# A change to a kernel

A Trainium2 kernel in raw Bass. Each change is traced through the code before it is run; then its result is given, and at the end why.

## The inputs

From the reference program:

~~~python
kernel_name = 'mk_gnn_preln_d4_gnn_r8_75f967'
~~~

The reference program's inputs, by name, type and shape:

~~~text
x: float32 [12500, 128]
src: int32 [200000]
dst: int32 [200000]
edge_attr_16: float32 [200000, 16]
edge_attr_6: float32 [200000, 6]
edge_type_8: int32 [200000]
L0_gnn_Wq: float32 [128, 128]
L0_gnn_bq: float32 [128]
L0_gnn_Wk: float32 [128, 128]
L0_gnn_bk: float32 [128]
L0_gnn_Wv: float32 [128, 128]
L0_gnn_bv: float32 [128]
L0_gnn_Ws: float32 [128, 128]
L0_gnn_bs: float32 [128]
L0_gnn_Wg: float32 [384, 1]
L0_gnn_bg: float32 [1]
L0_gnn_gamma: float32 [128]
L0_gnn_beta: float32 [128]
L0_gnn_alpha: float32 []
L1_gnn_weight: float32 [8, 128, 128]
L1_gnn_self_weight: float32 [128, 128]
L2_gnn_W_edge: float32 [16, 128]
L2_gnn_b_edge: float32 [128]
L2_gnn_W1: float32 [128, 256]
L2_gnn_b1: float32 [256]
L2_gnn_gamma: float32 [256]
L2_gnn_beta: float32 [256]
L2_gnn_W2: float32 [256, 128]
L2_gnn_b2: float32 [128]
L3_gnn_W: float32 [128, 128]
L3_gnn_b: float32 [128]
L3_gnn_We: float32 [6, 128]
L3_gnn_be: float32 [128]
~~~

## The kernel

This version passes the check below. Parts that the changes do not touch are left out, as marked.

~~~python
from contextlib import ExitStack
import numpy as np
import concourse.bass as bass
from concourse import mybir
from concourse.alu_op_type import AluOpType as ALU
P = 128
F = 128
N = 12500
E = 200000
R = 8
H = 4
D = F // H
D1 = D + 1
HD = H * D1
W = -(-N // P)
NP = W * P
ET = -(-E // P)
LAST = N - (W - 1) * P
GT = 4
RING = 8
NREC = 4
RG = 4
BT = RG * GT
TILES = -(-(ET * P + W * (P - 1)) // P)
GROUPS = -(-TILES // BT) * RG
NT = GROUPS * GT
BLOCKS = NT // BT
CH = 32
CHUNKS = -(-ET // CH)
MOVES = -(-ET // BT)
C7 = 7
G4 = 4
WIN4 = [(w, min(G4, W - w)) for w in range(0, W, G4)]
IDX, IDX8, LOC, TYP, ONE, ATT = range(6)
# ... lines 35 to 40 stand in the diff
AX = mybir.AxisListType.X
SIDES = ("dst", "src")
FAR = {"dst": "src", "src": "dst"}
COLS = {"dst": CD, "src": CS}
def wide(ap, n):
    return ap.unsqueeze(2).to_broadcast([ap.shape[0], ap.shape[1], n])
def over(ap, m):
    return ap.unsqueeze(1).to_broadcast([ap.shape[0], m, ap.shape[1]])
def row_of(ap):
    return ap.rearrange("(a n) -> a n", a=1)
def windows_of(e, win, first, n):
    return e.bass.values_load_multi_w_load_instructions(win[0:1, first:first + n], engines=[e.engine],
# ... lines 53 to 56 left out
def build_program(nc, a, out):
    ctx = ExitStack()
    with ctx:
        k = Kernel()
        k.nc, k.a, k.out = nc, a, out
        k.sem = lambda name: ctx.enter_context(nc.semaphore(name))
        k.sb = lambda name, shape, dt=F32: ctx.enter_context(nc.sbuf_tensor(name, shape, dt))
# ... lines 64 to 71 left out
        k.banks = ctx.enter_context(nc.psum_tensor("banks", [P, 8, 512], F32))
        k.psum = [k.banks[:, i, :] for i in range(8)]
        k.totals = k.banks[:, 0:2, :].rearrange("p b n -> p (b n)")[:, 0:(W + 1) * R].rearrange("p (w r) -> p w r", r=R)
        k.win = {"dst": k.sb("win_dst", [1, NT], I32), "src": k.sb("win_src", [1, NT], I32)}
        k.row_src = k.sb("row_src", [P, ET], I32)
        k.s_rec = [k.sem(f"s_rec{i}") for i in range(NREC)]
        k.rec_base = 0
        k.s_ring = [k.sem(f"s_ring{i}") for i in range(RING)]
        k.ring_base = 0
        k.s_store = [k.sem(f"s_store{i}") for i in range(4)]
        k.store_base = [0] * 4
        k.s_mark, k.s_product, k.s_sum = k.sem("s_mark"), k.sem("s_product"), k.sem("s_sum")
        k.s_weigh, k.s_flat, k.s_look, k.s_turn = (k.sem(f"s_{n}") for n in ("weigh", "flat", "look", "turn"))
        k.passes = k.relations = 0
        k.s_var, k.s_std, k.s_norm, k.s_h = (k.sem(f"s_{n}") for n in ("var", "std", "norm", "h"))
        k.s_chain = k.sem("s_chain")
        k.chain = 0
        k.norms = k.rows = 0
        constants(k)
        sort_edges(k)
        k.acc_flat = k.sb("acc", [P, (W + 1) * (F + 17)])
        part = lambda n: k.acc_flat[:, 0:(W + 1) * n].rearrange("p (w n) -> p w n", n=n)
        k.acc, k.acc17, k.acc7 = part(F), part(F + 17), part(F + 7)
# ... lines 95 to 99 left out
        attention_to_relation(k)
        relation_pass(k, "dst")
        relation_pass(k, "src")
        gine_tables(k)
        sum_pass(k, "src", k.acc17, 17)
        gine_end(k)
        sum_pass(k, "dst", k.acc7, 7)
        edge_conv_end(k)
def scratch(k, ctx, phase):
    return lambda name, shape, dt=F32: ctx.enter_context(k.nc.sbuf_tensor(f"{name}_{phase}", shape, dt))
def constants(k):
    k.col_i = k.sb("col_i", [P, P], I32)
# ... lines 112 to 121 stand in the diff
        e.memset(k.ident[:, :], 0.0).then_inc(s_made, 1)
        e.wait_ge(s_made, 3)
        e.affine_select(out=k.ident[:, :], in_=k.ident[:, :], compare_op=ALU.not_equal, fill=1.0, base=0,
# ... lines 125 to 139 stand in the diff
    for j in range(CHUNKS):
        yield "dst", j
        if j < first:
            continue
        for m in range(CHUNKS * (j - first) // span, CHUNKS * (j + 1 - first) // span):
            yield "src", m
        for w in range(done, W * (j + 1 - first) // span):
            yield "window", w
        done = W * (j + 1 - first) // span
def chunk(j):
    return j % 2, j * CH, min(CH, ET - j * CH)
def scattered(j):
    return 16 * sum(chunk(i)[2] for i in range(j % 2, j + 1, 2))
def sort_edges(k):
    a = k.a
    with ExitStack() as ctx:
        sb = scratch(k, ctx, "sort")
        typ_i = sb("typ_i", [P, ET], I32)
        typ = sb("typ", [P, ET])
        node = {s: sb(f"node_{s}", [P, ET], I32) for s in SIDES}
        idx8 = {s: sb(f"idx8_{s}", [P, ET], I32) for s in SIDES}
        loc = {s: sb(f"loc_{s}", [P, ET]) for s in SIDES}
        row = {"dst": sb("row_dst", [P, ET], I32), "src": k.row_src}
        tmp_i = sb("tmp_i", [P, ET], I32)
# ... lines 164 to 169 left out
        tiles_i = sb("tiles_i", [P, W], I32)
        tiles = sb("tiles", [P, W])
        ends = sb("ends", [P, W])
        base = sb("base", [P, W])
        end_col = sb("end_col", [W, 1])
        step_i = sb("step_i", [W, NT], I32)
        passed = sb("passed", [W, NT])
        blank = {s: sb(f"blank_{s}", [P, BT, COLS[s]]) for s in SIDES}
# ... lines 178 to 188 left out
        s_in, s_w4 = k.sem("s_in"), k.sem("s_w4")
        s_blank, s_fill, s_steps, s_staged1 = k.sem("s_blank"), {s: k.sem(f"s_fill_{s}") for s in SIDES}, k.sem("s_steps"), k.sem("s_stage_ones")
        s_rank, s_total, s_ends, s_passed = k.sem("s_rank"), k.sem("s_total"), k.sem("s_ends"), k.sem("s_passed")
        s_att = {s: [k.sem(f"s_att_{s}{i}") for i in range(2)] for s in SIDES}
        s_staged = {s: k.sem(f"s_staged_{s}") for s in SIDES}
        s_out = {s: [k.sem(f"s_out_{s}{i}") for i in range(2)] for s in SIDES}
        s_x = [k.sem(f"s_x{i}") for i in range(2)]
        s_ht, s_tr, s_mm, s_qv, s_kept = (k.sem(f"s_{n}") for n in ("ht", "tr", "mm", "qv", "kept"))
        s_kstore = [k.sem(f"s_kstore{i}") for i in range(4)]
# ... lines 198 to 202 left out
        at = {}
        chunks = W // C7
        def ranks(e):
# ... lines 206 to 208 left out
            for i, s in enumerate(SIDES):
                e.wait_ge(s_rank, n)
                e.tensor_scalar(tmp_i[:, :], node[s][:, :], 7, None, ALU.arith_shift_right).then_inc(s_rank, 1)
# ... lines 212 to 214 left out
                e.tensor_scalar(tmp_i[:, :], node[s][:, :], P - 1, None, ALU.bitwise_and).then_inc(s_rank, 1)
                e.wait_ge(s_rank, n + 3)
                e.tensor_copy(loc[s][:, :], tmp_i[:, :]).then_inc(s_rank, 1)
                e.scalar_tensor_tensor(out=idx8[s][:, :], in0=node[FAR[s]][:, :], scalar=float(R), in1=typ_i[:, :],
                                       op0=ALU.mult, op1=ALU.add).then_inc(s_rank, 1)
# ... lines 220 to 240 left out
                e.tensor_tensor(base[:, :], ends[:, :], tiles[:, :], ALU.subtract).then_inc(s_rank, 1)
                e.wait_ge(s_rank, n + 6)
                e.tensor_scalar(base[:, :], base[:, :], float(P), -1.0, ALU.mult, ALU.add).then_inc(s_rank, 1)
                e.wait_ge(s_rank, n + 7)
                e.tensor_tensor(base[:, :], base[:, :], pb[:, 0:W], ALU.add).then_inc(s_rank, 1)
                n += 8
                e.wait_ge(s_rank, n)
                for w in range(W):
# ... lines 249 to 253 left out
                    e.tensor_tensor_scan(rank[:, b, :], hit[:, b, :], hit[:, b, :], base[:, w:w + 1], ALU.add, ALU.bypass).then_inc(s_rank, 1)
# ... lines 255 to 264 left out
                e.scalar_tensor_tensor(out=row[s][:, :], in0=row[s][:, :], scalar=float(NT), in1=tmp_i[:, :],
                                       op0=ALU.mult, op1=ALU.add).then_inc(s_rank, 1)
# ... lines 267 to 275 left out
                for c in range(0, NT, 512):
                    m = min(512, NT - c)
                    e.wait_ge(s_passed, n - at["passed", s] + 1 + i * -(-NT // 512))
# ... lines 279 to 297 left out
        def tensor(e):
            for i, s in enumerate(SIDES):
                e.wait_ge(s_rank, at["count", s])
                e.matmul(pt[:, 0:W], k.ones[:, :], count[:, :], start=True, stop=True)
                e.matmul(pb[:, 0:W], k.before[:, :], count[:, :], start=True, stop=True).then_inc(s_total, 1)
                e.wait_ge(s_rank, at["row", s])
                e.transpose(pt[0:W, 0:P], ends[:, :], k.ident[:, :]).then_inc(s_ends, 1)
                for j, c in enumerate(range(0, NT, 512)):
                    m = min(512, NT - c)
                    e.wait_ge(s_rank, at["passed", s] + j)
                    e.matmul(ps[0:1, 0:m], k.ones[0:W, 0:1], passed[:, c:c + m], start=True, stop=True).then_inc(s_passed, 1)
            e.wait_ge(s_rank, at["windows", "src"])
            for w in range(W):
                b, s = w % 2, w % 4
                e.wait_ge(k.s_h, w + 1)
                if w >= 2:
                    e.wait_ge(s_ht, w - 1)
                e.transpose(k.psum[b][:, 0:P], h[:, b, :], k.ident[:, :]).then_inc(s_tr, 1)
                bank = k.psum[2 + s]
                if not w:
                    e.wait_ge(s_w4, 8 * 16)
                if w >= 4:
                    e.wait_ge(s_qv, w - 3)
                    e.wait_ge(s_kept, w - 3)
                e.wait_ge(s_ht, w + 1)
                e.matmul(bank[:, :], ht[:, b, :], w4[:, :, :].rearrange("p a f -> p (a f)"), start=True, stop=False)
                e.matmul(bank[:, :], k.ones[0:1, :], b4[:, :, :].rearrange("p a f -> p (a f)"), start=False, stop=True).then_inc(s_mm, 1)
        def staged(e, s, j):
            b, c, n = chunk(j)
            if j == 0:
                e.wait_ge(s_staged1, 2)
                e.wait_ge(s_rank, at["row", s])
# ... lines 330 to 337 left out
            e.copy(to[:, b, 0:n, ATT:], att[s][:, b, 0:n, :]).then_inc(s_staged[s], 1)
        def scalar(e):
            for kind, j in sort_steps():
# ... lines 341 to 350 left out
                e.activation(h[:, b, :], xin[:, c % 2, i, :], ACT.Relu, bias=moments[:, c % 2, i, 0:1],
                             scale=moments[:, c % 2, i, 1:2]).then_inc(k.s_h, 1)
# ... lines 353 to 355 left out
                e.copy(ht[:, b, :], k.psum[b][:, 0:P]).then_inc(s_ht, 1)
# ... lines 357 to 361 left out
                e.copy(kept[:, s, F:2 * F], bank[:, 3 * F:4 * F]).then_inc(s_kept, 1)
        def gpsimd(e):
            for i, s in enumerate(SIDES):
                e.memset(blank[s][:, :, :], 0.0).then_inc(s_blank, 1)
                e.wait_ge(s_blank, 2 * i + 1)
                e.memset(blank[s][:, :, LOC:LOC + 1], -1.0).then_inc(s_blank, 1)
            e.iota(step_i[:, :], [[1, NT]], base=0, channel_multiplier=0).then_inc(s_steps, 1)
# ... lines 369 to 383 left out
        def sync(e):
            e.dma_start(node["src"][:, :], a["src"].rearrange("(p t) -> p t", p=P)).then_inc(s_in, 16)
            e.dma_start(node["dst"][:, :], a["dst"].rearrange("(p t) -> p t", p=P)).then_inc(s_in, 16)
# ... lines 387 to 390 left out
            for i, s in enumerate(SIDES):
                e.wait_ge(s_blank, 2 * i + 2)
                for b in range(BLOCKS):
                    e.dma_start(k.rec[s][:, b * BT:(b + 1) * BT, :], blank[s][:, :, :]).then_inc(s_fill[s], 16)
# ... lines 395 to 428 left out
def normalize(k, e, x, stats, moments, n, c):
# ... lines 430 to 440 left out
    e.scalar_tensor_tensor(out=moments[:, 0:n, 0], in0=moments[:, 0:n, 0], scalar=-1.0, in1=moments[:, 0:n, 1],
                           op0=ALU.mult, op1=ALU.mult).then_inc(k.s_norm, 1)
# ... lines 443 to 445 left out
class Stream:
    def __init__(self, k, s, recs, far=None):
        self.k, self.rec, self.recs, self.far = k, k.rec[s], recs, far
        self.rec_base, self.ring_base = k.rec_base, k.ring_base
    def load(self, e, c):
        e.dma_start(self.recs[:, c % NREC, :, :], self.rec[:, c * BT:(c + 1) * BT, :]).then_inc(self.k.s_rec[c % NREC], 16)
    def loaded(self, g):
        c = g // RG
        return self.k.s_rec[c % NREC], self.rec_base + 16 * (c // NREC + 1)
    def gather(self, e, g, table, column):
        for t in range(GT):
            index = self.rows(g, column, column + 1)[:, t, :].bitcast(I32)
# ... lines 458 to 461 left out
    def rows(self, g, lo, hi):
        t = g % RG * GT
        return self.recs[:, g // RG % NREC, t:t + GT, lo:hi]
    def close(self):
        self.k.rec_base += 16 * (BLOCKS // NREC)
        if self.far is not None:
            self.k.ring_base += 16 * GT * (GROUPS // RING)
assert BLOCKS % NREC == 0 and GROUPS % RING == 0
def steps(leads):
    for step in range(-max(leads), GROUPS):
        yield [step + lead if 0 <= step + lead < GROUPS else None for lead in leads]
def attention_pass(k):
    keys, acc, col = k.x, k.sums, k.col
    top = k.sb("top", [P, W + 1, H])
    with ExitStack() as ctx:
        sb = scratch(k, ctx, "att")
        st = Stream(k, "dst", sb("recs", [P, NREC, BT, CD]), sb("far", [P, RING, GT, 2 * F]))
# ... lines 479 to 490 stand in the diff
        drop = sb("drop", [P, 4, GT, H])
        over_top = sb("over_top", [P, 2, GT * H])
        mix = sb("mix", [P, 2, GT, HD + R])
        mixed = [mix[:, b, :, 0:HD].rearrange("p t (h d) -> p t h d", h=H) for b in (0, 1)]
        away = sb("away", [P, GT, P], BF16)
        moved = sb("moved", [P, NREC, BT, CS])
        sums = [k.psum[t // 2][:, t % 2 * (HD + R):(t % 2 + 1) * (HD + R)] for t in range(GT)]
# ... lines 498 to 517 stand in the diff
                    e.wait_ge(s_sum, 2 * GT * (c - NREC + 1) * RG)
                st.load(e, c)
                if c < MOVES:
                    b, n = c % NREC, columns(c)
                    if c >= NREC:
                        e.wait_ge(s_placed[b], placed(c - NREC))
                    e.dma_start(moved[:, b, 0:n, :], k.raw_src[:, c * BT:c * BT + n, :]).then_inc(s_moved[b], 16)
            e.wait_ge(s_keys, 16)
        def gpsimd(e):
# ... lines 527 to 532 stand in the diff
                if g >= RING:
                    e.wait_ge(s_mix, g - RING + 1)
                st.gather(e, g, k.table_qv, IDX)
                c, first = g // RG, g % RG * GT
                if c >= MOVES:
                    continue
                b = c % NREC
                if first == 0:
                    e.wait_ge(s_moved[b], 16 * (c // NREC + 1))
                for i in range(first, min(first + GT, columns(c))):
                    t = c * BT + i
                    e.indirect_dma_start(out=flat_src, out_offset=bass.IndirectOffsetOnAxis(ap=k.row_src[:, t:t + 1], axis=0),
                                         in_=moved[:, b, i, :], in_offset=None).then_inc(s_placed[b], 16)
# ... lines 546 to 552 stand in the diff
                        e.wait_ge(s_hot, g5)
# ... lines 554 to 564 stand in the diff
                        e.wait_ge(s_product, g5 - 7)
                    e.activation(hot[:, g5 % 8, :, :], away[:, :, :], ACT.Relu, bias=k.ones[:, 0:1], scale=-1.0).then_inc(s_hot, 1)
                if g1 is not None:
                    e.wait_ge(s_hot, g1 + 1)
                    if g1 >= 2:
                        e.wait_ge(s_product, g1 - 1)
                    e.copy(hot_f[:, g1 % 2, :, :], hot[:, g1 % 8, :, :]).then_inc(s_widen, 1)
                    e.wait_ge(s_below, g1 + 1)
                    e.activation(mixed[g1 % 2][:, :, :, D], over_top[:, g1 % 2, :].rearrange("p (t h) -> p t h", t=GT),
                                 ACT.Exp).then_inc(s_weight, 1)
                    e.wait_ge(s_top, (GT + 2) * (g1 + 1))
# ... lines 576 to 603 stand in the diff
                    if g4 >= 1:
                        e.wait_ge(s_score, 4 * (g4 - 1) + 1)
                    for t in range(GT):
                        i = e.matmul(key_rows[:, t, :], hot_t[:, g4 % 4, t, :], keys[:, bass.ds(at[t], 1), :].rearrange("p a f -> p (a f)"),
                                     start=True, stop=True)
                    i.then_inc(s_key, 1)
                if g2 is not None:
                    spreads(g2, 0)
# ... lines 612 to 617 stand in the diff
                        i = e.matmul(top_rows[:, t * H:(t + 1) * H], hot_t[:, g1 % 4, t, :], new_top[:, g1 % 2, t, :], start=True, stop=True)
                    i.then_inc(s_top_row, 1)
                if g2 is not None:
                    spreads(g2, 1)
                if g5 is not None:
                    e.wait_ge(s_hot, g5 + 1)
                    if g5 >= 4:
# ... lines 625 to 633 stand in the diff
                    if g1 >= 1:
                        e.wait_ge(s_sum, 2 * GT * g1)
                    for t in range(GT):
                        i = e.matmul(sums[t], hot_f[:, g1 % 2, t, :], mix[:, g1 % 2, t, :], start=True, stop=True)
# ... lines 638 to 644 stand in the diff
                    e.wait_ge(s_reduce, 2 * (g + 1))
                    if g >= 2:
                        e.wait_ge(s_fade, g - 1)
                mine = top[:, bass.ds(at[g][t], 1), :].rearrange("p a h -> p (a h)")
                if g or t:
                    e.wait_ge(s_top, (GT + 2) * g + t)
                e.tensor_tensor(old_top[:, g % 2, t, :], mine, mine, ALU.max)
                e.tensor_tensor(mine, mine, tile_top[:, g % 2, t, :], ALU.max).then_inc(s_top, 1)
            def fade_sum(g, t):
                if t == 0:
                    at[g] = windows_of(e, win, g * GT, GT)
                    e.wait_ge(s_fade, g + 1)
                mine = acc[:, bass.ds(at[g][t], 1), 0:HD].rearrange("p a (h d) -> p (a h) d", h=H)
                if g or t:
                    e.wait_ge(s_sum, 2 * GT * g + 2 * t)
                e.tensor_tensor(mine, mine, wide(drop[:, g % 4, t, :], D1), ALU.mult).then_inc(s_sum, 1)
            def gather_up(g, t):
                if t == 0:
                    e.wait_ge(s_product, g + 1)
                mine = acc[:, bass.ds(at[g][t], 1), :].rearrange("p a c -> p (a c)")
                e.wait_ge(s_sum, 2 * GT * g + 2 * t + 1)
                e.tensor_tensor(mine, mine, sums[t], ALU.add).then_inc(s_sum, 1)
            def tile_tops(g, half):
                e.wait_ge(s_spread, 2 * g + half + 1)
                t = 2 * half
# ... lines 670 to 675 stand in the diff
                    fade_sum(g0, 0)
                if g1 is not None:
                    running_top(g1, 1)
                if g3 is not None:
                    e.wait_ge(s_score, 4 * g3 + 1)
                    e.tensor_reduce(score[:, g3 % 4, :], qk[:, :, :].rearrange("p t (h d) -> p (t h) d", h=H), AX, ALU.add).then_inc(s_score, 1)
                if g1 is not None:
                    running_top(g1, 2)
                if g0 is not None:
                    gather_up(g0, 0)
                if g1 is not None:
                    running_top(g1, 3)
                if g0 is not None:
                    fade_sum(g0, 1)
                if g1 is not None:
                    e.wait_ge(s_top, (GT + 2) * g1 + GT)
# ... lines 692 to 700 stand in the diff
                    e.wait_ge(s_top, (GT + 2) * g1 + GT + 1)
# ... lines 702 to 708 stand in the diff
                    e.wait_ge(s_top_row, g1 + 1)
                    e.tensor_tensor(over_top[:, g1 % 2, :], score[:, g1 % 4, :], top_rows, ALU.subtract).then_inc(s_below, 1)
                if g0 is not None:
                    gather_up(g0, 2)
                if g2 is not None:
                    tile_tops(g2, 0)
                if g0 is not None:
                    fade_sum(g0, 3)
                if g1 is not None:
                    if g1 >= 2:
                        e.wait_ge(s_product, g1 - 1)
                    e.tensor_tensor(mix[:, g1 % 2, :, HD:], over(col[:, 0:R], GT), st.rows(g1, TYP, TYP + 1).to_broadcast([P, GT, R]), ALU.is_equal)
                    e.wait_ge(s_weight, g1 + 1)
                    e.tensor_tensor(mixed[g1 % 2][:, :, :, 0:D], st.far[:, g1 % RING, :, F:2 * F].rearrange("p t (h d) -> p t h d", h=H),
                                    mixed[g1 % 2][:, :, :, D:D1].to_broadcast([P, GT, H, D]), ALU.mult).then_inc(s_mix, 1)
                if g0 is not None:
                    gather_up(g0, 3)
                if g2 is not None:
                    tile_tops(g2, 1)
                if g4 is not None:
                    e.wait_ge(s_key, g4 + 1)
                    e.wait_ge(*st.gathered(g4))
                    if g4 >= 1:
                        e.wait_ge(s_score, 4 * (g4 - 1) + 2)
                    e.tensor_tensor(qk[:, :, :], st.far[:, g4 % RING, :, 0:F], key_rows, ALU.mult).then_inc(s_score, 1)
# ... lines 734 to 739 left out
        st.close()
def count_edges(k):
    with ExitStack() as ctx:
        sb = scratch(k, ctx, "count")
        st = Stream(k, "src", sb("recs", [P, NREC, BT, CS]))
        zero = sb("zero", [P, 512], BF16)
        hot = sb("hot", [P, NREC, BT, P], BF16)
        kind = sb("kind", [P, NREC, BT, R], BF16)
        s_zero, s_marked, s_counted, s_total = (k.sem(f"s_c_{n}") for n in ("zero", "marked", "counted", "total"))
        def sync(e):
            for c in range(BLOCKS):
                if c >= NREC:
                    e.wait_ge(s_counted, c - NREC + 1)
                st.load(e, c)
        def vector(e):
            e.memset(zero[:, :], 0.0).then_inc(s_zero, 1)
            for c in range(BLOCKS):
                b = c % NREC
                e.wait_ge(*st.loaded(c * RG))
                if c >= NREC:
                    e.wait_ge(s_counted, c - NREC + 1)
# ... lines 761 to 766 left out
        def tensor(e):
            e.wait_ge(s_zero, 1)
            for i in range(2):
                e.matmul(k.psum[i], zero[:, 0:P], zero[:, :], start=True, stop=True)
            for c in range(BLOCKS):
                at = windows_of(e, k.win["src"], c * BT, BT)
                e.wait_ge(s_marked, 2 * (c + 1))
                for t in range(BT):
                    i = e.matmul(k.totals[:, bass.ds(at[t], 1), :].rearrange("p a r -> p (a r)"), hot[:, c % NREC, t, :],
                                 kind[:, c % NREC, t, :], start=False, stop=True, skip_group_check=True)
                i.then_inc(s_counted, 1)
# ... lines 778 to 782 left out
def attention_to_relation(k):
    a = k.a
    with ExitStack() as ctx:
        sb = scratch(k, ctx, "rel_tables")
# ... lines 787 to 801 left out
        s_par, s_rest, s_z, s_gate, s_used = (k.sem(f"s_r_{n}") for n in ("par", "rest", "z", "gate", "used"))
        s_skip = [k.sem(f"s_r_skip{i}") for i in range(2)]
        s_tr, s_ht, s_mm, s_lo, s_hi, s_own = (k.sem(f"s_r_{n}") for n in ("tr", "ht", "mm", "lo", "hi", "own"))
# ... lines 805 to 815 left out
        def attention_end(e):
            chained(e.tensor_tensor(w_skip[:, :], wg[:, 0, :], wg[:, 2, :], ALU.add))
            chained(e.tensor_tensor(w_agg[:, :], wg[:, 1, :], wg[:, 2, :], ALU.subtract))
            for c in range(chunks):
# ... lines 820 to 841 left out
                e.tensor_tensor(tmp[:, :, :], s, agg[:, :, :], ALU.subtract).then_inc(s_used, 1)
# ... lines 843 to 872 left out
        base = k.rows
        def vector(e):
# ... lines 875 to 886 left out
            def norm_rows(c):
                follow(e)
                if c >= 1:
                    e.wait_ge(k.s_h, base + (c - 1) * C7)
# ... lines 891 to 894 left out
            for w in range(W):
# ... lines 896 to 901 left out
                e.tensor_copy(xw[:, s, 0:4 * F], k.psum[2 + b]).then_inc(s_lo, 1)
                e.tensor_copy(k.acc[:, w, :], k.psum[6 + b][:, 0:F]).then_inc(s_own, 1)
                next(end, None)
            e.wait_ge(s_own, W)
            e.memset(k.acc[:, W, :], 0.0).then_inc(s_own, 1)
        def scalar(e):
            def gate(c):
                e.wait_ge(s_z, c + 1)
                e.activation(z[:, c % 2, :], z[:, c % 2, :], ACT.Sigmoid, bias=bg[:, :]).then_inc(s_gate, 1)
            def rows_of(w):
                (c, i), b = divmod(w, C7), w % 2
                if i == 0:
                    deviation(k, e, moments[:, c % 2, :, 1], turns["rows", c])
                    e.wait_ge(k.s_norm, turns["rows", c] + 1)
                if w >= 2:
                    e.wait_ge(s_tr, w - 1)
                e.activation(h[:, b, :], k.x[:, w, :], ACT.Relu, bias=moments[:, c % 2, i, 0:1],
                             scale=moments[:, c % 2, i, 1:2]).then_inc(k.s_h, 1)
            def turned(w):
# ... lines 921 to 923 left out
                e.copy(ht[:, w % 2, :], k.psum[w % 2][:, 0:P]).then_inc(s_ht, 1)
# ... lines 925 to 939 left out
            for w in range(W):
# ... lines 941 to 948 left out
                e.copy(xw[:, s, 4 * F:8 * F], k.psum[4 + b]).then_inc(s_hi, 1)
                ended(1)
        def tensor(e):
            def turn(w):
                e.wait_ge(k.s_h, base + w + 1)
                if w >= 2:
                    e.wait_ge(s_ht, w - 1)
                e.transpose(k.psum[w % 2][:, 0:P], h[:, w % 2, :], k.ident[:, :]).then_inc(s_tr, 1)
            turn(0)
            for w in range(W):
                b = w % 2
                if w + 1 < W:
                    turn(w + 1)
                if not w:
                    e.wait_ge(s_rest, 32)
                e.wait_ge(s_ht, w + 1)
                if w >= 2:
                    e.wait_ge(s_lo, w - 1)
                e.matmul(k.psum[2 + b], ht[:, b, :], wr[:, 0:4, :].rearrange("p r f -> p (r f)"), start=True, stop=True)
                if w >= 2:
                    e.wait_ge(s_hi, w - 1)
                e.matmul(k.psum[4 + b], ht[:, b, :], wr[:, 4:8, :].rearrange("p r f -> p (r f)"), start=True, stop=True)
                if w >= 2:
                    e.wait_ge(s_own, w - 1)
                e.matmul(k.psum[6 + b][:, 0:F], ht[:, b, :], ws[:, :], start=True, stop=True).then_inc(s_mm, 1)
        def sync(e):
            e.dma_start(k.x[:, 0:W, :], a["x"].rearrange("(w p) f -> p w f", p=P)).then_inc(s_par, 16)
            e.dma_start(wg[:, :, :].rearrange("p a f -> p (a f)"), a["L0_gnn_Wg"].rearrange("n a -> a n").to_broadcast([P, 3 * F])).then_inc(s_par, 16)
# ... lines 977 to 989 left out
            for w in range(W):
                e.wait_ge(s_lo, w + 1)
                e.wait_ge(s_hi, w + 1)
# ... lines 993 to 1006 left out
def relation_pass(k, side):
    with ExitStack() as ctx:
        sb = scratch(k, ctx, f"rel_{side}")
        st = Stream(k, side, sb("recs", [P, NREC, BT, COLS[side]]), sb("far", [P, RING, GT, F]))
        win, acc = k.win[side], k.acc
        hot = sb("hot", [P, 4, GT, P], BF16)
# ... lines 1013 to 1017 left out
        turned = [k.psum[i][:, 0:256].bitcast(BF16).rearrange("p (t n) -> p t n", t=GT) for i in (0, 1)]
# ... lines 1019 to 1021 left out
        def sync(e):
            for c in range(BLOCKS):
                if c >= NREC:
                    e.wait_ge(k.s_mark, p0 + (c - NREC + 1) * RG)
                    e.wait_ge(*st.gathered((c - NREC + 1) * RG - 1))
                st.load(e, c)
        def gpsimd(e):
            for g in range(GROUPS):
                if g % RG == 0:
                    e.wait_ge(*st.loaded(g))
# ... lines 1032 to 1040 left out
        def tensor(e):
            for g3, g2, g0 in steps((3, 2, 0)):
                if g0 is not None:
                    e.wait_ge(k.s_weigh, 3 * (q0 + g0 + 1))
                    e.wait_ge(*st.gathered(g0))
                    if g0 >= 4:
                        e.wait_ge(k.s_sum, GT * (p0 + g0 - 3))
                    for t in range(GT):
                        i = e.matmul(sums[g0 % 4][:, t, :], hot_s[:, g0 % 4, t, :], st.far[:, g0 % RING, t, :], start=True, stop=True)
                    i.then_inc(k.s_product, 1)
                if g2 is not None:
                    at = windows_of(e, win, g2 * GT, GT)
                    e.wait_ge(k.s_flat, q0 + g2 + 1)
                    if g2 >= 2:
                        e.wait_ge(k.s_weigh, 3 * (q0 + g2 - 2) + 1)
                    for t in range(GT):
                        i = e.matmul(shares[g2 % 2][:, t, :], hot_t[:, g2 % 4, t, :], k.inverse[:, bass.ds(at[t], 1), :].rearrange("p a r -> p (a r)"),
                                     start=True, stop=True)
                    i.then_inc(k.s_look, 1)
                if g3 is not None:
                    e.wait_ge(k.s_mark, p0 + g3 + 1)
                    if g3 >= 2:
                        e.wait_ge(k.s_flat, q0 + g3 - 1)
                    for t in range(GT):
                        i = e.transpose(turned[g3 % 2][:, t, :], hot[:, g3 % 4, t, :], k.ident_b[:, :])
                    i.then_inc(k.s_turn, 1)
        def vector(e):
            for g3, g1, g0 in steps((3, 1, 0)):
# ... lines 1069 to 1086 left out
                if g0 is not None:
                    at = windows_of(e, win, g0 * GT, GT)
# ... lines 1089 to 1107 left out
def gine_tables(k):
    with ExitStack() as ctx:
        sb = scratch(k, ctx, "gine_tables")
        h, stats, moments = sb("h", [P, 2, C7, F]), sb("stats", [P, 2, C7, 6]), sb("moments", [P, 2, C7, 2])
        s_add, s_copy, s_out = k.sem("s_g_add"), k.sem("s_g_copy"), [k.sem(f"s_g_out{i}") for i in range(2)]
        rows = k.table_h.rearrange("(w p) f -> p w f", p=P)
        chunks, norms, h0 = W // C7, k.norms, k.rows
        def vector(e):
            for c in range(chunks):
                mine = k.x[:, c * C7:(c + 1) * C7, :]
# ... lines 1118 to 1150 left out
def sum_pass(k, side, acc, extra):
    n_all = F + extra
    with ExitStack() as ctx:
        sb = scratch(k, ctx, f"sum_{side}")
        st = Stream(k, side, sb("recs", [P, NREC, BT, COLS[side]]), sb("far", [P, RING, GT, F]))
        hot = sb("hot", [P, RING, GT, P])
        win, p0 = k.win[side], k.passes * GROUPS
        def bank(g, t):
            at = t % 2 * n_all
# ... lines 1160 to 1172 left out
        def tensor(e):
            for g in range(GROUPS):
                e.wait_ge(k.s_mark, p0 + g + 1)
                e.wait_ge(*st.gathered(g))
                if g >= 4:
                    e.wait_ge(k.s_sum, GT * (p0 + g - 3))
                b = g % RING
                for t in range(GT):
                    e.matmul(bank(g, t)[:, 0:F], hot[:, b, t, :], st.far[:, b, t, :], start=True, stop=True)
                    i = e.matmul(bank(g, t)[:, F:n_all], hot[:, b, t, :], st.rows(g, ONE, ONE + extra)[:, t, :], start=True, stop=True)
                i.then_inc(k.s_product, 1)
        def vector(e):
            for g3, g0 in steps((3, 0)):
# ... lines 1186 to 1191 left out
                if g0 is not None:
                    at = windows_of(e, win, g0 * GT, GT)
# ... lines 1194 to 1207 left out
def gine_end(k):
    a = k.a
    with ExitStack() as ctx:
        sb = scratch(k, ctx, "gine_end")
# ... lines 1212 to 1226 left out
        rows = k.table_h.rearrange("(w p) f -> p w f", p=P)
# ... lines 1228 to 1258 left out
        def tensor(e):
            e.wait_ge(s_par, 8 * 16)
            for j, (w0, n) in enumerate(WIN4):
                b, m = j % 2, n * P
                if j >= 2:
                    e.wait_ge(s_et, j - 1)
                for i in range(n):
                    t = e.transpose(k.psum[b][0:17, i * P:(i + 1) * P], k.acc17[:, w0 + i, F:F + 17], k.ident[:, :])
                t.then_inc(s_etr, 1)
                if j >= 2:
                    e.wait_ge(s_aggt, j - 1)
                e.wait_ge(s_et, j + 1)
                for i in range(n):
                    e.matmul(k.psum[2 + b][:, i * P:(i + 1) * P], k.acc17[:, w0 + i, 0:F], k.ident[:, :], start=True, stop=False)
                    t = e.matmul(k.psum[2 + b][:, i * P:(i + 1) * P], wc[:, :], et[:, b, i * P:(i + 1) * P], start=False, stop=True)
                t.then_inc(s_agg, 1)
                e.wait_ge(s_aggt, j + 1)
                if j >= 2:
                    e.wait_ge(s_hid, 2 * (j - 1))
                for c in range(2):
                    t = e.matmul(k.psum[4 + 2 * b + c][:, 0:m], w1[:, c * F:(c + 1) * F], aggt[:, b, 0:m], start=True, stop=True)
                t.then_inc(s_hp, 1)
            for j, (w0, n) in enumerate(WIN4):
                b = j % 2
                e.wait_ge(s_warm, 2 * (j + 1))
                if j >= 2:
                    e.wait_ge(s_x, j - 1)
                for i in range(n):
                    for c in range(2):
                        e.matmul(k.psum[b][:, i * P:(i + 1) * P], warm[:, b, c, i * P:(i + 1) * P], w2[:, c, :], start=(c == 0), stop=False)
                    t = e.matmul(k.psum[b][:, i * P:(i + 1) * P], k.ones[0:1, :], b2[:, :], start=False, stop=True)
                t.then_inc(s_mlp, 1)
# ... lines 1291 to 1362 left out
def edge_conv_end(k):
    a = k.a
    with ExitStack() as ctx:
        sb = scratch(k, ctx, "conv_end")
# ... lines 1367 to 1369 left out
        rows = sb("rows", [P, 2, G4, F])
        s_par, s_bias, s_etr, s_et, s_agg, s_aggt, s_lin, s_sum = (k.sem(f"s_v_{n}") for n in ("par", "bias", "etr", "et", "agg", "aggt", "lin", "sum"))
# ... lines 1372 to 1383 left out
        def tensor(e):
            for j, (w0, n) in enumerate(WIN4):
                b = j % 2
                if j >= 2:
                    e.wait_ge(s_et, j - 1)
                for i in range(n):
                    t = e.transpose(k.psum[b][0:7, i * P:(i + 1) * P], k.acc7[:, w0 + i, F:F + 7], k.ident[:, :])
                t.then_inc(s_etr, 1)
                if j >= 2:
                    e.wait_ge(s_aggt, j - 1)
                for i in range(n):
                    t = e.transpose(k.psum[2 + b][:, i * P:(i + 1) * P], k.acc7[:, w0 + i, 0:F], k.ident[:, :])
                t.then_inc(s_agg, 1)
                if j == 0:
                    e.wait_ge(s_par, 4 * 16)
                    e.wait_ge(s_bias, 1)
                e.wait_ge(s_et, j + 1)
                e.wait_ge(s_aggt, j + 1)
                if j >= 2:
                    e.wait_ge(s_sum, j - 1)
                for i in range(n):
                    e.matmul(k.psum[4 + b][:, i * P:(i + 1) * P], aggt[:, b, i * P:(i + 1) * P], w3[:, :], start=True, stop=False)
                    t = e.matmul(k.psum[4 + b][:, i * P:(i + 1) * P], et[:, b, i * P:(i + 1) * P], wc[:, :], start=False, stop=True)
                t.then_inc(s_lin, 1)
# ... lines 1408 to 1453 left out
~~~

## The check

Each version is built for the chip and then run in the instruction-level simulator with its race detector on. The run must end, and the outputs must be finite and agree with the reference within bounds. A version can fail by a data race, a semaphore race, a deadlock, NaN or inf, wrong values, a read of memory that it has not written, or a refusal by the build. The simulator fills memory that was never written with NaN and refuses most reads of bytes that still belong to an earlier tile. The race detector takes semaphore waits and drains, with what follows from them, as order. Queue order serves between TensorE's matmuls and transposes, except in the row-tile case below; on another engine it does not order a compute instruction's write after an earlier compute instruction's read, whatever the distance. It also counts as data races, when nothing orders them, two engines on one PSUM bank and 32-partition quadrant, reads included; two matmuls from different row tiles of one tiling mode into one bank and quadrant; and two Pool instructions in which different Q7 cores both read or both write the same 16 partitions, the cores being counted from each operand's start partition. A wait on an engine's compute instruction covers its earlier compute instructions. Most reads of SBUF or PSUM bytes last written under another tensor's name are refused, padding included.

## Change 1, to the kernel above

~~~diff
--- before.py
+++ after.py
@@ -35,6 +35,9 @@
 CD = ATT + 6
 CS = ATT + 16
 NONE = -1.0e30
+FAR_OFF = 2.0 ** 100
+PK = 16
+PKG = GT * PK
 EPS = 1e-5
 F32, BF16, I32, I16 = mybir.dt.float32, mybir.dt.bfloat16, mybir.dt.int32, mybir.dt.int16
 ACT = mybir.ActivationFunctionType
@@ -112,10 +115,22 @@
     k.col = k.sb("col", [P, P])
     k.ident = k.sb("ident", [P, P])
     k.ident_b = k.sb("ident_b", [P, P], BF16)
-    k.none4 = k.sb("none4", [P, H, P], BF16)
     k.ones = k.sb("ones", [P, P])
     k.before = k.sb("before", [P, P])
-    s_made, s_cast = k.sem("s_made"), k.sem("s_cast")
+    k.pick_score = k.sb("pick_score", [PKG, GT, P], BF16)
+    k.pick_place = k.sb("pick_place", [PKG, GT, P], BF16)
+    k.of_head = k.sb("of_head", [PKG, H])
+    s_made, s_cast, s_turned = k.sem("s_made"), k.sem("s_cast"), k.sem("s_const_turned")
+    ctx = ExitStack()
+    sb = scratch(k, ctx, "const")
+    node_i = sb("node_i", [P, 1], I32)
+    node = sb("node", [P, 1])
+    square = sb("square", [P, 1])
+    high = sb("high", [P, 1], BF16)
+    picks = sb("picks", [P, 3, GT, GT, PK], BF16)
+    flat = [picks[:, i, :, :, :].rearrange("p a t c -> p (a t c)") for i in range(3)]
+    diagonal = PKG + PK
+    turned = [k.psum[i][:, 0:256].bitcast(BF16).rearrange("p (t n) -> p t n", t=GT) for i in range(3)]
     def gpsimd(e):
         e.iota(k.col_i[:, :], [[1, P]], base=0, channel_multiplier=0).then_inc(s_made, 1)
         e.memset(k.ones[:, :], 1.0).then_inc(s_made, 1)
@@ -125,15 +140,46 @@
                         pattern=[[-1, P]], channel_multiplier=1).then_inc(s_made, 1)
         e.affine_select(out=k.before[:, :], in_=k.ones[:, :], compare_op=ALU.is_ge, fill=0.0, base=-1,
                         pattern=[[1, P]], channel_multiplier=-1).then_inc(s_made, 1)
+        e.iota(node_i[:, :], [[0, 1]], base=0, channel_multiplier=1).then_inc(s_made, 1)
+        e.memset(picks[:, :, :, :, :], 0.0).then_inc(s_made, 1)
     def vector(e):
-        e.wait_ge(s_made, 5)
+        e.wait_ge(s_made, 7)
         e.tensor_copy(k.col[:, :], k.col_i[:, :]).then_inc(s_cast, 1)
         e.tensor_copy(k.ident_b[:, :], k.ident[:, :]).then_inc(s_cast, 1)
-        e.wait_ge(s_cast, 2)
-        e.tensor_scalar(k.none4[:, :, :], over(k.ident_b[:, :], H), NONE, None, ALU.mult).then_inc(s_cast, 1)
+        e.tensor_copy(node[:, :], node_i[:, :]).then_inc(s_cast, 1)
+        e.wait_ge(s_cast, 3)
+        e.tensor_tensor(square[:, :], node[:, :], node[:, :], ALU.mult).then_inc(s_cast, 1)
+        e.wait_ge(s_cast, 4)
+        e.tensor_copy(high[:, :], square[:, :]).then_inc(s_cast, 1)
+        e.wait_ge(s_cast, 5)
+        e.tensor_tensor(square[:, :], square[:, :], high[:, :], ALU.subtract).then_inc(s_cast, 1)
+        e.wait_ge(s_cast, 6)
+        for t in range(GT):
+            at = t * diagonal
+            e.memset(flat[0][:, at:at + 2 * H], 1.0)
+            e.tensor_scalar(flat[1][:, at + 8:at + 9], node[:, :], 2 * FAR_OFF, None, ALU.mult)
+            e.memset(flat[1][:, at + 9:at + 11], -FAR_OFF)
+            e.tensor_scalar(flat[1][:, at + 11:at + 12], high[:, :], -FAR_OFF, None, ALU.mult)
+            e.tensor_scalar(flat[1][:, at + 12:at + 13], square[:, :], -FAR_OFF, None, ALU.mult)
+        for h in range(H):
+            e.memset(picks[:, 2, h, :, h:h + 1], 1.0)
+            e.memset(picks[:, 2, h, :, H + h:H + h + 1], 1.0)
+        e.memset(picks[:, 2, :, :, 2 * H:], 1.0).then_inc(s_cast, 1)
+        e.wait_ge(s_turned, 3)
+        e.tensor_copy(k.pick_score[:, :, :], turned[0][0:PKG, :, :])
+        e.tensor_copy(k.pick_place[:, :, :], turned[1][0:PKG, :, :])
+        e.tensor_copy(k.of_head[:, :], turned[2][0:PKG, :, 0])
+    def tensor(e):
+        e.wait_ge(s_cast, 7)
+        for i in range(3):
+            for t in range(GT):
+                m = e.transpose(turned[i][0:PKG, t, :], flat[i][:, t * PKG:(t + 1) * PKG], k.ident_b[:, :])
+            m.then_inc(s_turned, 1)
     with k.nc.Block() as block:
         block.gpsimd(gpsimd)
         block.vector(vector)
+        block.tensor(tensor)
+    ctx.close()
 def sort_steps():
     first, done = CHUNKS * 3 // 10, 0
     span = CHUNKS - first
@@ -479,12 +525,12 @@
         win = k.win["dst"]
         hot = sb("hot", [P, 8, GT, P], BF16)
         hot_f = sb("hot_f", [P, 2, GT, P])
-        cold = sb("cold", [P, 2, GT, P], BF16)
         hot_t = sb("hot_t", [P, 4, GT, P])
         qk = sb("qk", [P, GT, F])
         score = sb("score", [P, 4, GT * H])
-        s_hi = sb("s_hi", [P, 2, GT * H], BF16)
-        s_lo = sb("s_lo", [P, 2, GT * H], BF16)
+        packed = sb("packed", [P, NREC, BT, PK], BF16)
+        square = sb("square", [P, 2, BT])
+        rows = sb("rows", [PKG, 2, H, P], BF16)
         tile_top = sb("tile_top", [P, 2, GT, H])
         old_top = sb("old_top", [P, 2, GT, H])
         new_top = sb("new_top", [P, 2, GT, H])
@@ -498,20 +544,26 @@
         key_rows = k.psum[2][:, :].rearrange("p (t f) -> p t f", t=GT)
         turned = k.psum[3][:, 0:256].bitcast(BF16).rearrange("p (t n) -> p t n", t=GT)
         top_rows = k.psum[3][:, 256:256 + GT * H]
+        packed_t = k.psum[3][0:PKG, 320:320 + P // 2].bitcast(BF16)
         spread = k.banks[:, 4:4 + GT, :]
         flat_src = k.rec["src"].rearrange("p t c -> (p t) c")
-        names = ("hot", "chill", "widen", "weight", "fade", "turned", "key", "spread", "top_row", "turn", "mixed_sum", "tops", "acc",
+        names = ("hot", "place", "pack_t", "rows", "widen", "weight", "fade", "turned", "key", "spread", "top_row", "turn", "mixed_sum", "tops", "acc",
                  "score", "below", "reduce", "mix", "away", "clear", "keys")
-        s_hot, s_chill, s_widen, s_weight, s_fade, s_flat, s_key, s_spread, s_top_row, s_turn, s_product, s_top, s_sum, \
+        s_hot, s_place, s_pack_t, s_rows, s_widen, s_weight, s_fade, s_flat, s_key, s_spread, s_top_row, s_turn, s_product, s_top, s_sum, \
             s_score, s_below, s_reduce, s_mix, s_away, s_clear, s_keys = (k.sem(f"s_a_{n}") for n in names)
         s_moved = [k.sem(f"s_moved{i}") for i in range(NREC)]
         s_placed = [k.sem(f"s_placed{i}") for i in range(NREC)]
+        def parts(g, lo, hi):
+            t = g % RG * GT
+            return packed[:, g // RG % NREC, t:t + GT, lo:hi]
         def columns(c):
             return min(BT, ET - c * BT)
+        def by_tile(ap):
+            return ap.rearrange("p (t h) -> p t h", t=GT)
         def placed(c):
             return 16 * sum(columns(i) for i in range(c % NREC, c + 1, NREC))
         def sync(e):
-            e.wait_ge(s_clear, 3)
+            e.wait_ge(s_clear, 4)
             e.dma_start(keys[:, 0:W, :], k.kept[:, :, 0:F]).then_inc(s_keys, 16)
             for c in range(BLOCKS):
                 if c >= NREC:
@@ -527,6 +579,7 @@
             e.memset(top[:, :, :], NONE).then_inc(s_clear, 1)
             e.memset(k.acc_flat[:, :], 0.0).then_inc(s_clear, 1)
             e.memset(keys[:, W, :], 0.0).then_inc(s_clear, 1)
+            e.memset(packed[:, :, :, 2 * H:], 1.0).then_inc(s_clear, 1)
             for g in range(GROUPS):
                 if g % RG == 0:
                     e.wait_ge(*st.loaded(g))
@@ -546,7 +599,17 @@
             for c in range(MOVES - NREC, MOVES):
                 e.wait_ge(s_placed[c % NREC], placed(c))
         def scalar(e):
+            e.wait_ge(s_clear, 4)
             for g5, g3, g1 in steps((5, 3, 1)):
+                if g5 is not None and g5 % RG == 0:
+                    c = g5 // RG
+                    e.wait_ge(*st.loaded(g5))
+                    if c >= 2:
+                        e.wait_ge(s_place, 3 * (c - 1))
+                    place = st.recs[:, c % NREC, :, LOC]
+                    e.copy(packed[:, c % NREC, :, 8], place)
+                    e.activation(square[:, c % 2, :], place, ACT.Square).then_inc(s_place, 1)
+                    e.activation(packed[:, c % NREC, :, 9], place, ACT.Square).then_inc(s_place, 1)
                 if g5 is not None:
                     e.wait_ge(*st.loaded(g5))
                     if g5 >= 1:
@@ -554,11 +617,6 @@
                     for t in range(GT):
                         i = e.activation(away[:, t, :], col[:, :], ACT.Abs, bias=st.rows(g5, LOC, LOC + 1)[:, t, :], scale=-1.0)
                     i.then_inc(s_away, 1)
-                if g3 is not None:
-                    e.wait_ge(s_hot, g3 + 1)
-                    if g3 >= 2:
-                        e.wait_ge(s_spread, 2 * (g3 - 1))
-                    e.activation(cold[:, g3 % 2, :, :], hot[:, g3 % 8, :, :], ACT.Copy, bias=1.0, scale=-1.0).then_inc(s_chill, 1)
                 if g5 is not None:
                     e.wait_ge(s_away, g5 + 1)
                     if g5 >= 8:
@@ -576,28 +634,31 @@
                     e.activation(drop[:, g1 % 4, :, :], drop[:, g1 % 4, :, :], ACT.Exp).then_inc(s_fade, 1)
                 if g5 is not None:
                     e.wait_ge(s_turn, g5 + 1)
+                    if g5 >= 2:
+                        e.wait_ge(s_pack_t, g5 - 1)
                     if g5 >= 4:
                         e.wait_ge(s_top_row, g5 - 3)
                     e.copy(hot_t[:, g5 % 4, :, :], turned).then_inc(s_flat, 1)
+                if g3 is not None:
+                    e.wait_ge(s_pack_t, g3 + 1)
+                    if g3 >= 2:
+                        e.wait_ge(s_spread, 2 * (g3 - 1))
+                    for h in range(H):
+                        i = e.activation(rows[:, g3 % 2, h, :], packed_t, ACT.Copy, scale=k.of_head[:, h:h + 1])
+                    i.then_inc(s_rows, 1)
         def tensor(e):
             e.wait_ge(s_keys, 16)
             def spreads(g, half):
-                b = g % 2
                 if half == 0:
-                    e.wait_ge(s_score, 4 * (g + 1))
-                    e.wait_ge(s_chill, g + 1)
+                    e.wait_ge(s_rows, g + 1)
                 if g >= 1:
                     e.wait_ge(s_reduce, 2 * (g - 1) + half + 1)
+                mine = rows[:, g % 2, :, :].rearrange("p h n -> p (h n)")
                 for t in (2 * half, 2 * half + 1):
-                    e.matmul(spread[:, t, :], cold[:, b, t, :], k.none4[:, :, :].rearrange("p h n -> p (h n)"),
-                             start=True, stop=False, skip_group_check=True)
-                    for h in range(H):
-                        c = t * H + h
-                        for s in (s_hi, s_lo):
-                            i = e.matmul(spread[:, t, h * P:(h + 1) * P], s[:, b, c:c + 1].to_broadcast([P, P]), k.ident_b[:, :],
-                                         start=False, stop=(h == H - 1 and s is s_lo), skip_group_check=True)
+                    e.matmul(spread[:, t, :], k.pick_place[:, t, :], mine, start=True, stop=False)
+                    i = e.matmul(spread[:, t, :], k.pick_score[:, t, :], mine, start=False, stop=True)
                 i.then_inc(s_spread, 1)
-            for g5, g4, g2, g1 in steps((5, 4, 2, 1)):
+            for g5, g4, g3, g2, g1 in steps((5, 4, 3, 2, 1)):
                 if g4 is not None:
                     at = windows_of(e, win, g4 * GT, GT)
                     e.wait_ge(s_flat, g4 + 1)
@@ -612,6 +673,7 @@
                 if g1 is not None:
                     e.wait_ge(s_top, (GT + 2) * g1 + GT + 1)
                     e.wait_ge(s_flat, min(g1 + 4, GROUPS))
+                    e.wait_ge(s_rows, min(g1 + 2, GROUPS))
                     if g1 >= 1:
                         e.wait_ge(s_below, g1)
                     for t in range(GT):
@@ -625,9 +687,19 @@
                         e.wait_ge(s_below, g5 - 3)
                     if g5 >= 1:
                         e.wait_ge(s_flat, g5)
+                    if g5 >= 3:
+                        e.wait_ge(s_rows, g5 - 2)
                     for t in range(GT):
                         i = e.transpose(turned[:, t, :], hot[:, g5 % 8, t, :], k.ident_b[:, :])
                     i.then_inc(s_turn, 1)
+                if g3 is not None:
+                    e.wait_ge(s_score, 4 * (g3 + 1))
+                    e.wait_ge(s_place, 3 * (g3 // RG + 1))
+                    if g3 >= 2:
+                        e.wait_ge(s_below, g3 - 1)
+                    if g3 >= 1:
+                        e.wait_ge(s_rows, g3)
+                    e.transpose(packed_t, parts(g3, 0, PK).rearrange("p t c -> p (t c)"), k.ident_b[:, :]).then_inc(s_pack_t, 1)
                 if g1 is not None:
                     e.wait_ge(s_mix, g1 + 1)
                     e.wait_ge(s_widen, g1 + 1)
@@ -638,7 +710,7 @@
                     i.then_inc(s_product, 1)
         def vector(e):
             at = {}
-            e.wait_ge(s_clear, 3)
+            e.wait_ge(s_clear, 4)
             def running_top(g, t):
                 if t == 0:
                     at[g] = windows_of(e, win, g * GT, GT)
@@ -670,6 +742,10 @@
                 e.tensor_reduce(tile_top[:, g % 2, t:t + 2, :].rearrange("p t h -> p (t h)"),
                                 spread[:, t:t + 2, :].rearrange("p t (h n) -> p (t h) n", h=H), AX, ALU.max).then_inc(s_reduce, 1)
             for g4, g3, g2, g1, g0 in steps((4, 3, 2, 1, 0)):
+                if g4 is not None and g4 % RG == 0:
+                    c = g4 // RG
+                    e.wait_ge(s_place, 3 * c + 2)
+                    e.tensor_tensor(packed[:, c % NREC, :, 10], square[:, c % 2, :], packed[:, c % NREC, :, 9], ALU.subtract).then_inc(s_place, 1)
                 if g1 is not None:
                     running_top(g1, 0)
                 if g0 is not None:
@@ -692,9 +768,7 @@
                     e.tensor_tensor(new_top[:, g1 % 2, :, :], old_top[:, g1 % 2, :, :], tile_top[:, g1 % 2, :, :], ALU.max).then_inc(s_top, 1)
                 if g3 is not None:
                     e.wait_ge(s_score, 4 * g3 + 2)
-                    if g3 >= 2:
-                        e.wait_ge(s_spread, 2 * (g3 - 1))
-                    e.tensor_copy(s_hi[:, g3 % 2, :], score[:, g3 % 4, :]).then_inc(s_score, 1)
+                    e.tensor_copy(parts(g3, 0, H), by_tile(score[:, g3 % 4, :])).then_inc(s_score, 1)
                 if g0 is not None:
                     gather_up(g0, 1)
                 if g1 is not None:
@@ -702,7 +776,7 @@
                     e.tensor_tensor(drop[:, g1 % 4, :, :], old_top[:, g1 % 2, :, :], new_top[:, g1 % 2, :, :], ALU.subtract).then_inc(s_top, 1)
                 if g3 is not None:
                     e.wait_ge(s_score, 4 * g3 + 3)
-                    e.tensor_tensor(s_lo[:, g3 % 2, :], score[:, g3 % 4, :], s_hi[:, g3 % 2, :], ALU.subtract).then_inc(s_score, 1)
+                    e.tensor_tensor(parts(g3, H, 2 * H), by_tile(score[:, g3 % 4, :]), parts(g3, 0, H), ALU.subtract).then_inc(s_score, 1)
                 if g0 is not None:
                     fade_sum(g0, 2)
                 if g1 is not None:
~~~

### Trace

1. The diff by hunk.
- Constants: `FAR_OFF`=2^100, `PK`=16, `PKG`=64.
- `constants`: `none4` goes; `pick_score`, `pick_place`, `of_head`, scratch, `s_turned` and a tensor stream on banks 0-2 come.
- Pool there: two more increments on `s_made`.
- `attention_pass` buffers: `cold`, `s_hi`, `s_lo` go; `packed`, `square`, `rows` come.
- PSUM: `packed_t` in bank 3, partitions 0-63, columns 320-383. Semaphores: `chill` goes; `place`, `pack_t`, `rows` come.
- Pool: a fourth `s_clear`. Scalar: place columns, later `rows`. Tensor: new `spreads`, a packed transpose, more waits. Vector: column 10, hi and lo into `packed`.

2. Constants, counts. `s_made`: iota, ones, ident memset, two selects, `node_i`, `picks` = 7; vector waits 7. `s_cast`: col, ident_b, node = 3, square 4, high 5, residual 6, last memset 7. Each in-place or dependent read has its wait, and tensor waits 7. The unwaited memsets touch disjoint columns: at, at+8, at+9..10, at+11, at+12, with at = 80t.

3. Is every transposed element written? `picks` is zeroed whole under `s_made` 7. A transpose takes [128,64] to [64,128], bf16 in and out, even runs on 4-byte starts, one bank per i. Vector reads after `s_turned` 3, which covers all twelve transposes. The final copies have no increment; later users are in other Blocks, as with `k.col`. `ctx.close()` follows the Block, and the persistent tensors were allocated before the scratch, so nothing live is freed.

4. Contents. Offset 80t in flat order (a,t,c) is a=t, t'=t. So `pick_score[j,t,m]`=1 for j=(t,0..7). `pick_place` at (t,8) is 2·2^100·m, at 9 and 10 −2^100, at 11 −2^100·high(m²), at 12 −2^100·residual. `of_head[j,h]` reads a=h at partition 0: 1 for c=h, c=4+h and c≥8.

5. Does the square cancel exactly? `packed` columns 8..12 hold loc, hi(loc²), lo(loc²), 1, 1. The sum is −2^100·(m−loc)². m and loc are at most 127, exact in bf16; squares are below 2^14, so residuals after an 8-bit rounding fit bf16. All partial sums are integers below 2^24 times 2^100: exact in fp32 in any order. At m=loc the first matmul leaves 0 and the second adds hi+lo. Elsewhere the value is at most −2^100 ≈ −1.27e30, below `NONE`, so the maximum keeps `NONE`. For padding, loc=−1 gives (m+1)² ≥ 1. The largest magnitude is about 2^114: no infinity.

6. Is `packed` fully written before the transpose? Columns 8..15 come from Pool under `s_clear` 4, which scalar and vector wait for. Columns 8 and 9 are scalar's, 10 vector's, 0..7 vector's per group. Tensor waits `s_score` 4(g3+1) and `s_place` 3(g3//4+1). For g3=0: 4 and 3. All covered; column 8's plain copy precedes scalar's increments on the same engine.

7. `s_place` ambiguity. Scalar adds 2 per block and vector 1. Could scalar's block c+1 stand in for vector's block c? Scalar reaches g5=4c+4 only after its g5=4c+3 copy, which waits `s_pack_t` 4c+2; pack_t of group 4c waited `s_place` 3c+3, hence vector's increment. So the counts are unique. `square[c%2]` reuse waits 3(c−1), which contains vector's read of block c−2.

8. Bank 3 has three regions and three engines. Take a step with g1=n, g5=n+4, g3=n+2.
- Top rows write: waits `s_flat` n+4, `s_rows` n+2, `s_below` n; all earlier reads are finished.
- Vector reads top rows, giving `s_below` n+1. The turned write waits g5−3=n+1 and `s_rows` g5−2=n+2. The packed write waits `s_below` g3−1=n+1 and `s_rows` n+2.
- Scalar's turned copy might overlap tensor's packed write, but it waits `s_pack_t` g5−1=n+3, that very transpose.
- Scalar's read of `packed_t` waits n+3, and the next top rows write waits `s_rows` n+3. Vector cannot read beside it.

9. Bank 3 at the ends. g5=0 and 1 have no g3. g5=2: packed 0 follows the turned write, and the copy waits `s_pack_t` 1. g5=3 waits `s_rows` 1. Tail: with g5 None, top rows at g1=GROUPS−4 already waited `s_flat` GROUPS; `s_rows` is capped by `min`. No open pair.

10. Spread banks 4..7, one per t: start=True place, then start=False score, same K=64 row tile at partition 0. No other group uses those banks here, so no clearing between them. `s_reduce` guards each half. `rows[g3%2]` reuse waits `s_spread` 2(g3−1), both halves of group g3−2. The removed waits on `s_chill` and `s_score` go with removed reads; `spreads` reads only `rows` and constants, under `s_rows` g+1.

11. Reuse of `packed` after 16 groups: vector has since waited `s_spread` values that follow the old transposes and its own lo reads. The removed `s_spread` wait before hi is thus harmless. Blocks of `recs` are reloaded on `s_sum`, long after the place reads.

12. Deadlock? In one step tensor's top rows need vector's `s_top` and last step's scalar. Vector's below needs top rows. Turned needs below and scalar's early hot. Packed needs vector's lo, which precedes below. Scalar's copy needs packed, but weight and fade were issued earlier, so vector's mix proceeds and tensor's sums follow. Scalar `rows` needs last step's spreads. No cycle.

13. Operand legality and names. 22 names unpack into 22. The scalar engine may read bf16 PSUM at any element-aligned address and take a per-partition scale, as the Trainium skill's PSUM and ScalarE pages state. `packed_t` is [64,128] bf16 and `rows` are 64 partitions from 0. Pool touches no PSUM.

14. Space. Attention-phase sum in bytes: x 50688, acc 57420, win 13312, row_src 6252, constants 4880, top 1584, recs 2816, far 32768, hot 8192, hot_f 4096, hot_t 8192, qk 2048, score 256, packed 2048, square 128, rows 2048, tops 384, drop 256, over_top 128, mix 4480, away 1024, moved 5376: 208376, taking x and acc as these sizes. The Trainium skill's SBUF page leaves about 212992 usable, so 4616 remain. `k.inverse`, if already live, would take 3168 and still fit. Other unseen allocations cannot be judged; growth is about 3.1 KiB.

15. Weighing. No fault stands. The riskiest new access is `packed_t` in bank 3 beside turned and top rows, closed by `e.wait_ge(s_pack_t, g5 - 1)` and `e.wait_ge(s_rows, min(g1 + 2, GROUPS))`. A leftover risk is SBUF space from unseen lines. The forecast is a pass.

Verdict before the run: it passes the check (chance of passing: 82 in 100).

### Result

The version passed the check. It also gave the right result on a Trainium2 chip.

## Why change 1 passed

A near version failed with a data race:

~~~text
PsumBankConflict: PSUM bank conflict (core 0): Activation READ(banks) and the earlier PE WRITE(banks) both use PSUM bank 3, partitions 0-31, and nothing orders them: the earlier instruction is PE instruction #341 and engine Activation is only synchronized with PE instructions through #340.
Prior Instruction I-32231 :  PE Matmult wait:S[s_a_place]>=3 out=[dt.bfloat16@banks_set+3712:[[8192, 64], [1, 128]]] in=[dt.bfloat16@ident_b_set:[[128, 128], [1, 128]], dt.bfloat16@packed_att_set:[[1024, 128], [1, 64]]] start_tensor_calc=True stop_tensor_calc=True is_transpose=True tile_size=(128, 64) tile_position=(0, 0)  update:S[s_a_pack_t]++1
[cut]
~~~

From that version to this one:

~~~diff
--- before.py
+++ after.py
@@ -635,4 +635,6 @@
                 if g5 is not None:
                     e.wait_ge(s_turn, g5 + 1)
+                    if g5 >= 2:
+                        e.wait_ge(s_pack_t, g5 - 1)
                     if g5 >= 4:
                         e.wait_ge(s_top_row, g5 - 3)
~~~

The easiest place to break is PSUM bank 3, which holds three regions: `turned`, `top_rows` and the new `packed_t`. Within one loop step the tensor engine transposes `hot` into `turned`, increments `s_turn`, then transposes `packed` into `packed_t` in the same bank. The scalar engine's `e.copy(hot_t[:, g5 % 4, :, :], turned)` waits `s_turn`, which covers only the first of these. Its columns differ from those of `packed_t`, but the check's stated rule and the Trainium skill's PSUM page both go by bank and 32-partition quadrant.

`e.wait_ge(s_pack_t, g5 - 1)` closes the pair. In that step g3 = g5 - 2, so the count g5 - 1 is exactly that step's packed transpose.

The near version lacks this wait. Its message names a PE write at `banks_set+3712`: 3712 = 3·1024 + 640 bf16 elements, so bank 3, fp32 column 320, the start of `packed_t`. It updates `s_a_pack_t`. Activation was synchronized only through PE #340, and the transpose is #341. The scalar instruction is cut off. It is likely the copy of `turned` at g5 = 2, beside group 0's packed transpose.

The opposite directions are held by `s_flat`, `s_rows` and `s_below` waits before each tensor write to the bank.

The trace in hindsight. The forecast was right. Step 8 decided it: it matched the turned copy's wait, n+3, with the packed transpose of group n+2, the pair that the near version left open. Step 9 carried this to g5=2, the likely trip of the message.

One number is false. Step 14 says "growth is about 3.1 KiB": the additions are 6288 bytes and the removals 3200, so 3088 bytes, 3.0 KiB. Its total of 208376 recounts correctly.

Step 14 had to assume the size of `k.x`, whose allocation is left out; that of `acc` is printed. The result settles the doubt about space. The successful run on the chip also shows the new PSUM reads and transposes working there.

To carry over. When a new matmul or transpose output is put into a PSUM bank that another engine already reads, check every existing read of that bank against the new write, in both directions and by bank and quadrant, even where the columns are disjoint.
